# A change to a kernel

A Trainium2 kernel in Tile for eight cores. Each change is traced through the code before it is run; then its result is given, and at the end why.

## The inputs

From the reference program:

~~~python
kernel_name = 'mk_adaln_d1_jaxref_r4_f8030c'
_drawn_inputs = setup_float32
def setup_float32(seed: int=0):
    np.random.seed(seed)
    _w = jnp.asarray
    def _L0_attn_setup():
        import jax, jax.numpy as jnp
        import numpy as np
        BATCH, SEQ, D_MODEL, D_STATE = (4, 1024, 512, 256)
        key = jax.random.key(0)
        kx, kb, kc = jax.random.split(key, 3)
        x = jax.random.normal(kx, (BATCH, SEQ, D_MODEL), dtype=jnp.float32)
        B = jax.random.normal(kb, (D_STATE, D_MODEL), dtype=jnp.float32) * 0.01
        C = jax.random.normal(kc, (D_MODEL, D_STATE), dtype=jnp.float32) * 0.01
        D = jnp.zeros((D_MODEL,), dtype=jnp.float32)
        return {'x': x, 'B': B, 'C': C, 'D': D}
    _L0_attn_in = _L0_attn_setup()
    def _L0_ffn_setup():
        import jax, jax.numpy as jnp
        import numpy as np
        E = 8
        K = 2
        DIM = 512
        INTER = 352
        N_SHARED = 2
        STD = 0.02
        key = jax.random.key(0)
        ks = jax.random.split(key, 9)
        B, S = (2, 512)
        return {'x': jax.random.normal(ks[0], (B, S, DIM), dtype=jnp.float32), 'gate_w': jax.random.normal(ks[1], (E, DIM), dtype=jnp.float32) * STD, 'router_bias': jnp.zeros((E,), dtype=jnp.float32), 'W1': jax.random.normal(ks[2], (E, DIM, INTER), dtype=jnp.float32) * STD, 'W3': jax.random.normal(ks[3], (E, DIM, INTER), dtype=jnp.float32) * STD, 'W2': jax.random.normal(ks[4], (E, INTER, DIM), dtype=jnp.float32) * STD, 'sw1': jax.random.normal(ks[5], (N_SHARED * INTER, DIM), dtype=jnp.float32) * STD, 'sw3': jax.random.normal(ks[6], (N_SHARED * INTER, DIM), dtype=jnp.float32) * STD, 'sw2': jax.random.normal(ks[7], (DIM, N_SHARED * INTER), dtype=jnp.float32) * STD}
    _L0_ffn_in = _L0_ffn_setup()
    _L0_c = _w((lambda *s: np.random.randn(*s).astype(np.float32) * 0.05)(1, 512))
    _L0_wmod = _w((lambda *s: np.random.randn(*s).astype(np.float32) * 0.05)(512, 6 * 512) * 512 ** (-0.5))
    _d = {'L0_attn_x': _L0_attn_in['x'], 'L0_attn_B': _L0_attn_in['B'], 'L0_attn_C': _L0_attn_in['C'], 'L0_attn_D': _L0_attn_in['D'], 'L0_ffn_gate_w': _L0_ffn_in['gate_w'], 'L0_ffn_router_bias': _L0_ffn_in['router_bias'], 'L0_ffn_W1': _L0_ffn_in['W1'], 'L0_ffn_W3': _L0_ffn_in['W3'], 'L0_ffn_W2': _L0_ffn_in['W2'], 'L0_ffn_sw1': _L0_ffn_in['sw1'], 'L0_ffn_sw3': _L0_ffn_in['sw3'], 'L0_ffn_sw2': _L0_ffn_in['sw2'], 'L0_c': _L0_c, 'L0_wmod': _L0_wmod}
    _x0 = _d['L0_attn_x']
    _d['L0_attn_x'] = jax.random.normal(jax.random.fold_in(jax.random.key(0), 1), (1, 2048, 512), dtype=_x0.dtype)
    del _x0
    return _d
def setup_float32(seed=0):
    import zlib
    import numpy as np
    out = dict(_drawn_inputs(seed))
    spreads = {'L0_attn_D': (0.0, 0.325), 'L0_ffn_router_bias': (0.0, 0.8)}
    factors = {'L0_attn_B': 6.532,
     'L0_attn_C': 6.521,
     'L0_ffn_gate_w': 8.0,
     'L0_ffn_W1': 7.96,
     'L0_ffn_W3': 7.806,
     'L0_ffn_W2': 7.794,
     'L0_ffn_sw1': 3.999,
     'L0_ffn_sw3': 3.911,
     'L0_ffn_sw2': 3.904}
    for name, (base, spread) in spreads.items():
        noise = np.random.default_rng([zlib.crc32(name.encode()), seed]).standard_normal(out[name].shape)
        drawn = base * np.exp(spread * noise) if base else spread * noise
        out[name] = jnp.asarray(drawn.astype(out[name].dtype))
    for name, factor in factors.items():
        out[name] = (out[name] * factor).astype(out[name].dtype)
    return out
def setup_inputs():
    return {k: jnp.asarray(v).astype(jnp.bfloat16) for k, v in setup_float32(0).items()}
~~~

## The kernel

This version passes the check below. Lines that stand in the diff are not repeated here, as marked.

~~~python
from concourse import mybir
import concourse.bass as bass
BF = mybir.dt.bfloat16
F32 = mybir.dt.float32
I32 = mybir.dt.int32
ACT = mybir.ActivationFunctionType
ALU = mybir.AluOpType
PE = mybir.EngineType.PE
G8 = [list(range(8))]
T = 256
D = 512
E = 8
HID = 352
SH = 704
MO = (0, 128, 224)
def input_shard_spec():
    every = ("core_a", "core_b", "hbm")
    return {"L0_attn_x": (None, every, None), "L0_wmod": (None, every)}
def kernel(tc, ins, outs):
    nc = tc.nc
    v, s, g, pe = nc.vector, nc.scalar, nc.gpsimd, nc.tensor
# ... lines 22 to 87 stand in the diff
        s.activation(sg[:], c_sb[:], ACT.Sigmoid)
# ... lines 89 to 221 stand in the diff
        maskb = K.tile([128, 2, E], BF, name="maskb")
        gates = K.tile([128, 2, E], F32, name="gates")
        gateb = K.tile([128, 2, E], BF, name="gateb")
        den = K.tile([128, 2], F32, name="den")
        posm = K.tile([128, 2, E], F32, name="posm")
        posb = K.tile([128, 2, E], BF, name="posb")
# ... lines 228 to 391 stand in the diff
~~~

## The check

Each version is built for the chip and then run in the instruction-level simulator with its race detector on. The run must end, and the outputs must be finite and agree with the reference within bounds. A version can fail by a data race, a semaphore race, a deadlock, NaN or inf, wrong values, a read of memory that it has not written, or a refusal by the build. The simulator fills memory that was never written with NaN and refuses most reads of bytes that still belong to an earlier tile. Tile gives a tile its slot at its first write; tiles of one tag take their slots in the order in which the code first writes them, while other ready work may be reordered; a deadlock over slots is found when the kernel is built.

## Change 1, to the kernel above

~~~diff
--- before.py
+++ after.py
@@ -22,66 +22,55 @@
     out = outs[0]
     with (
         tc.sbuf_pool(name="keep", bufs=1) as K,
-        tc.sbuf_pool(name="work", bufs=3) as W,
+        tc.sbuf_pool(name="work", bufs=4) as W,
+        tc.psum_pool(name="ps", bufs=1) as PS,
     ):
-        p1_cm = tc.sbuf_pool(name="first", bufs=1)
-        P1 = p1_cm.__enter__()
-        ps_cm = tc.psum_pool(name="ps", bufs=8)
-        PS = ps_cm.__enter__()
-        def bank(shape, dt=F32):
-            return PS.tile(shape, dt, name="bank", tag="bank")
+        banks = [PS.tile([128, 512], F32, name=f"bank{i}") for i in range(8)]
+        def f2(i):
+            return banks[i][:].rearrange("p (i f) -> p i f", i=2)
+        def b4(i):
+            return banks[i][:].bitcast(BF).rearrange("p (c f) -> p c f", c=4)
         c_sb = K.tile([128, 4], BF, name="c_sb")
-        wm = P1.tile([128, 4, 384], BF, name="wm")
-        x_sb = P1.tile([128, 2, D], BF, name="x_sb")
-        b_sb = P1.tile([128, 2, D], BF, name="b_sb")
-        cc_sb = P1.tile([128, 4, 256], BF, name="cc_sb")
-        d_sb = K.tile([128, 4], BF, name="d_sb")
-        gw_sb = P1.tile([8, D], BF, name="gw_sb")
+        wm = K.tile([128, 4, 384], BF, name="wm")
+        x_sb = K.tile([128, 2, D], BF, name="x_sb")
+        b_sb = K.tile([128, 2, D], BF, name="b_sb")
+        cc_sb = K.tile([128, 4, 256], BF, name="cc_sb")
+        d_row = K.tile([4, 128], BF, name="d_row")
+        gw_sb = K.tile([8, D], BF, name="gw_sb")
         rb_bc = K.tile([128, E], BF, name="rb_bc")
-        sw1 = P1.tile([128, 6, D], BF, name="sw1")
-        sw3 = P1.tile([128, 6, D], BF, name="sw3")
-        sw2 = P1.tile([128, 4, SH], BF, name="sw2")
+        sw1 = K.tile([128, 6, D], BF, name="sw1")
+        sw3 = K.tile([128, 6, D], BF, name="sw3")
+        sw2 = K.tile([128, 4, SH], BF, name="sw2")
         w1 = [K.tile([128, 4, HID], BF, name=f"w1_{e}") for e in range(E)]
         w3 = [K.tile([128, 4, HID], BF, name=f"w3_{e}") for e in range(E)]
         w2 = [K.tile([128, 3, D], BF, name=f"w2_{e}") for e in range(E)]
-        nc.sync.dma_start(out=wm[:], in_=ins["L0_wmod"][:, :].rearrange("(p k) n -> p k n", k=4))
-        s.dma_start(out=c_sb[:], in_=ins["L0_c"][0].rearrange("(p k) -> p k", k=4))
-        nc.sync.dma_start(out=x_sb[:], in_=ins["L0_attn_x"][0].rearrange("(a p) d -> p a d", p=128))
-        s.dma_start(out=b_sb[:], in_=ins["L0_attn_B"][:, :].rearrange("(a p) d -> p a d", p=128))
-        nc.sync.dma_start(out=cc_sb[:], in_=ins["L0_attn_C"][:, :].rearrange("(a p) d -> p a d", p=128))
-        s.dma_start(out=gw_sb[:], in_=ins["L0_ffn_gate_w"][:, :])
-        nc.sync.dma_start(out=d_sb[:], in_=ins["L0_attn_D"][:].rearrange("(c p) -> p c", p=128))
-        s.dma_start(out=rb_bc[:], in_=ins["L0_ffn_router_bias"][:].rearrange("(o e) -> o e", o=1).partition_broadcast(128) if False else ins["L0_ffn_router_bias"][:].unsqueeze(0).to_broadcast([128, E]))
-        for t, n in ((sw1, "L0_ffn_sw1"), (sw3, "L0_ffn_sw3")):
-            nc.sync.dma_start(out=t[:, 0:5, :], in_=ins[n][0:640, :].rearrange("(a p) d -> p a d", p=128))
-            nc.sync.dma_start(out=t[0:64, 5, :], in_=ins[n][640:704, :])
-        nc.sync.dma_start(out=sw2[:], in_=ins["L0_ffn_sw2"][:, :].rearrange("(a p) h -> p a h", p=128))
-        for e in range(E):
-            nc.sync.dma_start(out=w1[e][:], in_=ins["L0_ffn_W1"][e].rearrange("(c p) h -> p c h", p=128))
-            nc.sync.dma_start(out=w3[e][:], in_=ins["L0_ffn_W3"][e].rearrange("(c p) h -> p c h", p=128))
-        for e in range(E):
-            g.memset(w2[e][0:32, 2, :], 0.0)
-            nc.sync.dma_start(out=w2[e][:, 0:2, :], in_=ins["L0_ffn_W2"][e, 0:256, :].rearrange("(c p) d -> p c d", p=128))
-            nc.sync.dma_start(out=w2[e][32:128, 2, :], in_=ins["L0_ffn_W2"][e, 256:352, :])
         ident = K.tile([128, 128], BF, name="ident")
-        identf = P1.tile([128, 128], F32, name="identf")
         ones = K.tile([128, 128], BF, name="ones")
-        onesf = P1.tile([128, 128], F32, name="onesf")
-        d_f = K.tile([128, 4], F32, name="d_f")
-        v.tensor_copy(d_f[:], d_sb[:])
         upper = K.tile([128, 128], BF, name="upper")
         iota_r = K.tile([128, 256], BF, name="iota_r")
         iota_c = K.tile([128, 2], F32, name="iota_c")
         mhalf = K.tile([128, 2], F32, name="mhalf")
+        warm = K.tile([128, 2], F32, name="warm")
+        s.dma_start(out=c_sb[:], in_=ins["L0_c"][0].rearrange("(p k) -> p k", k=4))
+        nc.sync.dma_start(out=wm[:], in_=ins["L0_wmod"][:, :].rearrange("(p k) n -> p k n", k=4))
+        v.memset(warm[:], 0.0)
+        s.activation(warm[:, 0:1], warm[:, 1:2], ACT.Sigmoid)
+        nc.sync.dma_start(out=x_sb[:], in_=ins["L0_attn_x"][0].rearrange("(a p) d -> p a d", p=128))
+        nc.sync.dma_start(out=b_sb[:], in_=ins["L0_attn_B"][:, :].rearrange("(a p) d -> p a d", p=128))
+        nc.sync.dma_start(out=cc_sb[:], in_=ins["L0_attn_C"][:, :].rearrange("(a p) d -> p a d", p=128))
+        s.dma_start(out=gw_sb[:], in_=ins["L0_ffn_gate_w"][:, :])
+        s.dma_start(out=d_row[:], in_=ins["L0_attn_D"][:].rearrange("(c p) -> c p", p=128))
+        s.dma_start(out=rb_bc[:], in_=ins["L0_ffn_router_bias"][:].unsqueeze(0).to_broadcast([128, E]))
+        v.memset(ident[:], 0.0)
+        g.affine_select(out=ident[:], in_=ident[:], compare_op=ALU.not_equal, fill=1.0, base=0, pattern=[[-1, 128]], channel_multiplier=1)
         v.memset(ones[:], 1.0)
-        v.memset(onesf[:], 1.0)
         v.memset(mhalf[:], -0.5)
-        g.memset(identf[:], 0.0)
-        g.affine_select(out=identf[:], in_=identf[:], compare_op=ALU.not_equal, fill=1.0, base=0, pattern=[[-1, 128]], channel_multiplier=1)
-        v.tensor_copy(ident[:], identf[:])
         g.affine_select(out=upper[:], in_=ones[:], compare_op=ALU.is_gt, fill=0.0, base=0, pattern=[[1, 128]], channel_multiplier=-1)
         g.iota(iota_r[:], pattern=[[1, 256]], base=1, channel_multiplier=0, allow_small_or_imprecise_dtypes=True)
         g.iota(iota_c[:], pattern=[[128, 2]], base=1, channel_multiplier=1, allow_small_or_imprecise_dtypes=True)
+        v.memset(banks[0][:], 0.0)
+        for e in range(E):
+            v.memset(w2[e][0:32, 2, :], 0.0)
         sg = K.tile([128, 4], F32, name="sg")
         scf = K.tile([128, 4], F32, name="scf")
         sc = K.tile([128, 4, 2], BF, name="sc")
@@ -89,133 +78,209 @@
         v.tensor_tensor(scf[:], sg[:], c_sb[:], ALU.mult)
         v.tensor_copy(sc[:, :, 0], scf[:])
         v.tensor_tensor(sc[:, :, 1], scf[:], sc[:, :, 0], ALU.subtract)
-        mp = bank([128, 3, 2])
+        mp = banks[0][:, 0:6].rearrange("p (q i) -> p q i", i=2)
         for q in range(3):
             for k in range(4):
                 pe.matmul(mp[:, q, :], wm[:, k, q * 128:(q + 1) * 128], sc[:, k, :], start=(k == 0), stop=(k == 3))
         mine = K.tile([128, 3], F32, name="mine")
         mods = K.tile([128, 8, 3], F32, name="mods")
-        v.tensor_reduce(mine[:], mp[:], mybir.AxisListType.X, ALU.add)
+        got = v.tensor_reduce(mine[:], mp[:], mybir.AxisListType.X, ALU.add)
         with tc.collective(replica_groups=G8, shared_outs=[mods[:]], sems=1) as cc:
             (recv,) = cc.sems
             inc = cc.remote_dma_broadcast_einops(mods[:], mine[:], remote_sem=recv, repeat="R p f -> S p R f")
             cc.wait_inc(recv, inc, acquire=[mods[:]])
+        def stats(src, j, st, mv, rstd, nmr):
+            v.bn_stats(st[:, j, :], src)
+            v.bn_aggr(mv[:, j, :], st[:, j, :])
+            v.tensor_scalar(rstd[:, j:j + 1], mv[:, j, 1:2], 1e-5, None, ALU.add)
+            g.tensor_tensor(rstd[:, j:j + 1], rstd[:, j:j + 1], mhalf[:, j:j + 1], ALU.pow)
+            v.scalar_tensor_tensor(nmr[:, j:j + 1], mv[:, j, 0:1], -1.0, rstd[:, j:j + 1], ALU.mult, ALU.mult)
+        def norm(src, j, mv, rstd, nmr, full, hi, lo):
+            v.tensor_scalar(hi[:, j, :], src, mv[:, j, 0:1], rstd[:, j:j + 1], ALU.subtract, ALU.mult)
+            s.activation(full[:, j, :], src, ACT.Identity, bias=nmr[:, j:j + 1], scale=rstd[:, j:j + 1])
+            return v.tensor_tensor(lo[:, j, :], full[:, j, :], hi[:, j, :], ALU.subtract)
+        st1 = K.tile([128, 2, 6], F32, name="st1")
+        mv1 = K.tile([128, 2, 2], F32, name="mv1")
+        rs1 = K.tile([128, 2], F32, name="rs1")
+        nm1 = K.tile([128, 2], F32, name="nm1")
+        xf = K.tile([128, 2, D], F32, name="xf")
+        xhi = K.tile([128, 2, D], BF, name="xhi")
+        xlo = K.tile([128, 2, D], BF, name="xlo")
+        for j in range(2):
+            stats(x_sb[:, j, :], j, st1, mv1, rs1, nm1)
+        for j in range(2):
+            hold = norm(x_sb[:, j, :], j, mv1, rs1, nm1, xf, xhi, xlo)
+        def after(dma, inst):
+            tc.add_manual_dep(dma.ins, inst.ins.name, mybir.DependencyInfo(mybir.DependencyClass.Sync, mybir.DependencyReason.DATA), reason="the broadcast first")
+        first = True
+        for t, n in ((sw1, "L0_ffn_sw1"), (sw3, "L0_ffn_sw3")):
+            q = nc.sync.dma_start(out=t[:, 0:5, :], in_=ins[n][0:640, :].rearrange("(a p) d -> p a d", p=128))
+            if first:
+                after(q, hold)
+                first = False
+            nc.sync.dma_start(out=t[0:64, 5, :], in_=ins[n][640:704, :])
+        nc.sync.dma_start(out=sw2[:], in_=ins["L0_ffn_sw2"][:, :].rearrange("(a p) h -> p a h", p=128))
+        for e in range(E):
+            nc.sync.dma_start(out=w1[e][:], in_=ins["L0_ffn_W1"][e].rearrange("(c p) h -> p c h", p=128))
+            nc.sync.dma_start(out=w3[e][:], in_=ins["L0_ffn_W3"][e].rearrange("(c p) h -> p c h", p=128))
+        for e in range(E):
+            nc.sync.dma_start(out=w2[e][:, 0:2, :], in_=ins["L0_ffn_W2"][e, 0:256, :].rearrange("(c p) d -> p c d", p=128))
+            nc.sync.dma_start(out=w2[e][32:128, 2, :], in_=ins["L0_ffn_W2"][e, 256:352, :])
+        def flip(i, src, js=(0, 1)):
+            pt = b4(i)
+            for j in js:
+                for c in range(4):
+                    pe.transpose(pt[:, c, j * 128:(j + 1) * 128], src[:, j, c * 128:(c + 1) * 128], ident[:])
+            return pt
+        bT = K.tile([128, 4, 256], BF, name="bT")
+        s.copy(bT[:], flip(1, b_sb))
+        cT = K.tile([128, 2, D], BF, name="cT")
+        pt = banks[2][:].bitcast(BF).rearrange("p (n d) -> p n d", n=2)
+        for n in range(2):
+            for c in range(4):
+                pe.transpose(pt[:, n, c * 128:(c + 1) * 128], cc_sb[:, c, n * 128:(n + 1) * 128], ident[:])
+        v.tensor_copy(cT[:], pt)
+        gwT = K.tile([128, 4, E], BF, name="gwT")
+        d_f = K.tile([128, 4], F32, name="d_f")
+        pt = banks[0][:, 16:64].bitcast(BF)
+        for c in range(4):
+            pe.transpose(pt[:, c * E:(c + 1) * E], gw_sb[:, c * 128:(c + 1) * 128], ident[0:8, 0:8])
+        v.tensor_copy(gwT[:], pt[:, 0:32].rearrange("p (c e) -> p c e", c=4))
+        pe.transpose(pt[:, 32:36], d_row[:], ident[0:4, 0:4])
+        v.tensor_copy(d_f[:], pt[:, 32:36])
+        dD = K.tile([128, 4, 128], BF, name="dD")
+        for c in range(4):
+            v.tensor_scalar(dD[:, c, :], ident[:], d_f[:, c:c + 1], None, ALU.mult)
+        xhiT = K.tile([128, 4, T], BF, name="xhiT")
+        xloT = K.tile([128, 4, T], BF, name="xloT")
+        xcT = K.tile([128, 4, T], BF, name="xcT")
+        s.copy(xhiT[:], flip(3, xhi))
+        v.tensor_copy(xloT[:], flip(4, xlo))
+        parts = (xhiT, xloT, xcT)
+        pr = f2(5)
+        def pre(i):
+            for n in range(2):
+                for c in range(4):
+                    pe.matmul(pr[:, n, :], bT[:, c, n * 128:(n + 1) * 128], parts[i][:, c, :], start=(i == 0 and c == 0 and n == 0), stop=(i == 2 and c == 3), skip_group_check=True)
+        def skip(i):
+            for j in range(2):
+                for c in range(4):
+                    pe.matmul(banks[6 + j][:, c * 128:(c + 1) * 128], parts[i][:, c, j * 128:(j + 1) * 128], dD[:, c, :], start=(i == 0 and c == 0), stop=False, skip_group_check=True)
+        for i in range(2):
+            pre(i)
+        for i in range(2):
+            skip(i)
         m6 = mods[:].rearrange("p r f -> p (r f)").rearrange("p (j c) -> p j c", c=4)
-        one_c = K.tile([128, 2, 4], F32, name="one_c")
+        for c in range(4):
+            if c % 2 == 0:
+                v.tensor_scalar(xcT[:, c, :], xhiT[:, c, :], m6[:, 1, c:c + 1], m6[:, 0, c:c + 1], ALU.mult, ALU.add)
+            else:
+                s.activation(xcT[:, c, :], xhiT[:, c, :], ACT.Identity, bias=m6[:, 0, c:c + 1], scale=m6[:, 1, c:c + 1])
+        pre(2)
+        skip(2)
         sgn = K.tile([128, 2, 4], F32, name="sgn")
         gab = K.tile([128, 2, 4], F32, name="gab")
-        v.tensor_scalar(one_c[:], m6[:, 1::3, :], 1.0, None, ALU.add)
+        gh = K.tile([128, 2, 2, 4], BF, name="gh")
         v.tensor_scalar(sgn[:], m6[:, 2::3, :], 0.0, 2.0, ALU.is_ge, ALU.mult)
         v.scalar_tensor_tensor(gab[:], m6[:, 2::3, :], -1.0, m6[:, 2::3, :], ALU.mult, ALU.max)
         v.tensor_scalar(gab[:], gab[:], 0.25, None, ALU.max)
         v.scalar_tensor_tensor(gab[:], sgn[:], -1.0, gab[:], ALU.add, ALU.mult)
-        def norm(src_j, j, stats, mv, rstd, full, hi, lo):
-            v.bn_stats(stats[:, j, :], src_j)
-            v.bn_aggr(mv[:, j, :], stats[:, j, :])
-            v.tensor_scalar(rstd[:, j:j + 1], mv[:, j, 1:2], 1e-5, None, ALU.add)
-            g.tensor_tensor(rstd[:, j:j + 1], rstd[:, j:j + 1], mhalf[:, j:j + 1], ALU.pow)
-            v.tensor_scalar(full[:, j, :], src_j, mv[:, j, 0:1], rstd[:, j:j + 1], ALU.subtract, ALU.mult)
-            s.copy(hi[:, j, :], full[:, j, :])
-            v.tensor_tensor(lo[:, j, :], full[:, j, :], hi[:, j, :], ALU.subtract)
-        def flip(dst, src, copy):
-            pt = bank([128, 4, T], BF)
-            for j in range(2):
-                for c in range(4):
-                    pe.transpose(pt[:, c, j * 128:(j + 1) * 128], src[:, j, c * 128:(c + 1) * 128], ident[:])
-            if dst is not None:
-                copy(dst[:], pt[:])
-            return pt
-        st1 = K.tile([128, 2, 6], F32, name="st1")
-        mv1 = K.tile([128, 2, 2], F32, name="mv1")
-        rs1 = K.tile([128, 2], F32, name="rs1")
-        xf = P1.tile([128, 2, D], F32, name="xf")
-        xhi = P1.tile([128, 2, D], BF, name="xhi")
-        xlo = P1.tile([128, 2, D], BF, name="xlo")
-        for j in range(2):
-            norm(x_sb[:, j, :], j, st1, mv1, rs1, xf, xhi, xlo)
-        bT = P1.tile([128, 4, 256], BF, name="bT")
-        flip(bT, b_sb, s.copy)
-        gwT = K.tile([128, 4, E], BF, name="gwT")
-        pt = bank([128, 4, E], BF)
-        for c in range(4):
-            pe.transpose(pt[:, c, :], gw_sb[:, c * 128:(c + 1) * 128], ident[0:8, 0:8])
-        v.tensor_copy(gwT[:], pt[:])
-        cT = P1.tile([128, 2, D], BF, name="cT")
-        pt = bank([128, 2, D], BF)
+        v.tensor_copy(gh[:, 0], gab[:])
+        v.tensor_tensor(gh[:, 1], gab[:], gh[:, 0], ALU.subtract)
+        g_bc = K.tile([128, 2, D], F32, name="g_bc")
+        def spread(i, bk):
+            for c in range(4):
+                for h in range(2):
+                    pe.matmul(banks[bk][:, c * 128:(c + 1) * 128], gh[:, h, i, c:c + 1].to_broadcast([128, 128]), ident[:], start=(h == 0), stop=(h == 1))
+            s.copy(g_bc[:, i, :], banks[bk][:])
+        spread(0, 1)
+        one_c = K.tile([128, 4], F32, name="one_c")
+        v.tensor_scalar(one_c[:], m6[:, 4, :], 1.0, None, ALU.add)
+        gmf = K.tile([128, 4, E], F32, name="gmf")
+        gm = K.tile([128, 2, 4, E], BF, name="gm")
+        sbp = K.tile([128, 2, 4], BF, name="sbp")
+        v.tensor_tensor(gmf[:], gwT[:], one_c[:].unsqueeze(2).to_broadcast([128, 4, E]), ALU.mult)
+        v.tensor_copy(gm[:, 0], gmf[:])
+        v.tensor_tensor(gm[:, 1], gmf[:], gm[:, 0], ALU.subtract)
+        v.tensor_copy(sbp[:, 0, :], m6[:, 3, :])
+        v.tensor_tensor(sbp[:, 1, :], m6[:, 3, :], sbp[:, 0, :], ALU.subtract)
+        stf = K.tile([128, 2, T], F32, name="stf")
+        shi = K.tile([128, 2, T], BF, name="shi")
+        slo = K.tile([128, 2, T], BF, name="slo")
         for n in range(2):
-            for c in range(4):
-                pe.transpose(pt[:, n, c * 128:(c + 1) * 128], cc_sb[:, c, n * 128:(n + 1) * 128], ident[:])
-        v.tensor_copy(cT[:], pt[:])
-        dD = P1.tile([128, 4, 128], BF, name="dD")
-        for c in range(4):
-            v.tensor_scalar(dD[:, c, :], ident[:], d_f[:, c:c + 1], None, ALU.mult)
-        xhiT = P1.tile([128, 4, T], BF, name="xhiT")
-        xloT = P1.tile([128, 4, T], BF, name="xloT")
-        xcT = P1.tile([128, 4, T], BF, name="xcT")
-        flip(xhiT, xhi, s.copy)
-        flip(xloT, xlo, v.tensor_copy)
-        def modulated(dst, src, mul, add):
-            for c in range(4):
-                if c % 2 == 0:
-                    v.tensor_scalar(dst[:, c, :], src[:, c, :], mul[:, c:c + 1], add[:, c:c + 1], ALU.mult, ALU.add)
-                else:
-                    s.activation(dst[:, c, :], src[:, c, :], ACT.Identity, bias=add[:, c:c + 1], scale=mul[:, c:c + 1])
-        modulated(xcT, xhiT, m6[:, 1, :], m6[:, 0, :])
-        parts = (xhiT, xloT, xcT)
-        g_bc = K.tile([128, 2, D], F32, name="g_bc")
-        dg = P1.tile([128, 2, 4, 128], F32, name="dg")
-        for i in range(2):
-            p = bank([128, D])
-            for c in range(4):
-                v.tensor_scalar(dg[:, i, c, :], identf[:], gab[:, i, c:c + 1], None, ALU.mult)
-                pe.matmul(p[:, c * 128:(c + 1) * 128], onesf[:], dg[:, i, c, :], start=True, stop=True)
-            s.copy(g_bc[:, i, :], p[:])
-        stf = P1.tile([128, 2, T], F32, name="stf")
-        shi = P1.tile([128, 2, T], BF, name="shi")
-        slo = P1.tile([128, 2, T], BF, name="slo")
-        for n in range(2):
-            p = bank([128, T])
-            for i in range(3):
-                for c in range(4):
-                    pe.matmul(p[:], bT[:, c, n * 128:(n + 1) * 128], parts[i][:, c, :], start=(i == 0 and c == 0), stop=(i == 2 and c == 3))
-            s.activation(stf[:, n, :], p[:], ACT.Tanh)
+            s.activation(stf[:, n, :], pr[:, n, :], ACT.Tanh)
             v.tensor_copy(shi[:, n, :], stf[:, n, :])
             v.tensor_tensor(slo[:, n, :], stf[:, n, :], shi[:, n, :], ALU.subtract)
         x1 = K.tile([128, 2, D], F32, name="x1")
         st2 = K.tile([128, 2, 6], F32, name="st2")
         mv2 = K.tile([128, 2, 2], F32, name="mv2")
         rs2 = K.tile([128, 2], F32, name="rs2")
-        x2f = P1.tile([128, 2, D], F32, name="x2f")
-        x2hi = P1.tile([128, 2, D], BF, name="x2hi")
-        x2lo = P1.tile([128, 2, D], BF, name="x2lo")
-        for j in range(2):
-            p = bank([128, D])
+        nm2 = K.tile([128, 2], F32, name="nm2")
+        x2f = xf
+        x2hi = xhi
+        x2lo = xlo
+        for j in range(2):
+            for n in range(2):
+                for i, st in enumerate((shi, slo)):
+                    pe.matmul(banks[6 + j][:], st[:, n, j * 128:(j + 1) * 128], cT[:, n, :], start=False, stop=(i == 1 and n == 1), skip_group_check=True)
+        spread(1, 2)
+        for j in range(2):
+            v.tensor_tensor(x1[:, j, :], banks[6 + j][:], g_bc[:, 0, :], ALU.mult)
+            v.tensor_tensor(x1[:, j, :], x1[:, j, :], x_sb[:, j, :], ALU.add)
+            stats(x1[:, j, :], j, st2, mv2, rs2, nm2)
+            norm(x1[:, j, :], j, mv2, rs2, nm2, x2f, x2hi, x2lo)
+        swT = []
+        it = 0
+        SWB = (1, 2, 3, 4)
+        for i, t in enumerate((sw1, sw3)):
+            tT = K.tile([128, 4, SH], BF, name=f"swT{i}")
+            for c in range(4):
+                pt = banks[SWB[it % 4]][:].bitcast(BF)
+                for a in range(6):
+                    hp = 128 if a < 5 else 64
+                    pe.transpose(pt[:, a * 128:a * 128 + hp], t[0:hp, a, c * 128:(c + 1) * 128], ident[0:hp, 0:hp])
+                (v.tensor_copy if it % 2 else s.copy)(tT[:, c, :], pt[:, 0:SH])
+                it += 1
+            swT.append(tT)
+        sw2T = K.tile([128, 6, D], BF, name="sw2T")
+        for a in range(0, 6, 2):
+            pt = banks[SWB[it % 4]][:].bitcast(BF).rearrange("p (i d) -> p i d", i=2)
+            for i in range(2):
+                hp = 128 if a + i < 5 else 64
+                for c in range(4):
+                    pe.transpose(pt[0:hp, i, c * 128:(c + 1) * 128], sw2[:, c, (a + i) * 128:(a + i) * 128 + hp], ident[:])
+            if a < 4:
+                s.copy(sw2T[:, a:a + 2, :], pt)
+            else:
+                v.tensor_copy(sw2T[:, 4, :], pt[:, 0, :])
+                v.tensor_copy(sw2T[0:64, 5, :], pt[0:64, 1, :])
+            it += 1
+        h2T = K.tile([128, 4, T], BF, name="h2T")
+        x2hiT = xhiT
+        x2loT = xloT
+        pt = flip(5, x2hi)
+        for c in range(4):
+            if c % 2 == 0:
+                v.tensor_scalar(h2T[:, c, :], pt[:, c, :], one_c[:, c:c + 1], m6[:, 3, c:c + 1], ALU.mult, ALU.add)
+            else:
+                s.activation(h2T[:, c, :], pt[:, c, :], ACT.Identity, bias=m6[:, 3, c:c + 1], scale=one_c[:, c:c + 1])
+        v.tensor_copy(x2hiT[:], pt)
+        s.copy(x2loT[:], flip(6, x2lo))
+        scores = K.tile([128, 2, E], F32, name="scores")
+        lg = banks[0][:, 64:64 + 16].rearrange("p (j e) -> p j e", j=2)
+        for j in range(2):
             tj = slice(j * 128, (j + 1) * 128)
-            for i in range(3):
-                for c in range(4):
-                    pe.matmul(p[:, c * 128:(c + 1) * 128], parts[i][:, c, tj], dD[:, c, :], start=(i == 0 and c == 0), stop=False, skip_group_check=True)
-            for i, st in enumerate((shi, slo)):
-                for n in range(2):
-                    pe.matmul(p[:], st[:, n, tj], cT[:, n, :], start=False, stop=(i == 1 and n == 1), skip_group_check=True)
-            v.tensor_tensor(x1[:, j, :], p[:], g_bc[:, 0, :], ALU.mult)
-            v.tensor_tensor(x1[:, j, :], x1[:, j, :], x_sb[:, j, :], ALU.add)
-            norm(x1[:, j, :], j, st2, mv2, rs2, x2f, x2hi, x2lo)
-        h2T = K.tile([128, 4, T], BF, name="h2T")
-        x2hiT = P1.tile([128, 4, T], BF, name="x2hiT")
-        x2loT = P1.tile([128, 4, T], BF, name="x2loT")
-        x2cT = P1.tile([128, 4, T], BF, name="x2cT")
-        pt = flip(x2hiT, x2hi, s.copy)
-        modulated(h2T, pt, one_c[:, 1, :], m6[:, 3, :])
-        flip(x2loT, x2lo, v.tensor_copy)
-        modulated(x2cT, x2hiT, m6[:, 4, :], m6[:, 3, :])
-        parts2 = (x2hiT, x2loT, x2cT)
-        scores = K.tile([128, 2, E], F32, name="scores")
-        p = bank([128, 2, E])
-        for j in range(2):
-            for i in range(3):
-                for c in range(4):
-                    pe.matmul(p[:, j, :], parts2[i][:, c, j * 128:(j + 1) * 128], gwT[:, c, :], start=(i == 0 and c == 0), stop=(i == 2 and c == 3))
-        s.activation(scores[:], p[:], ACT.Sigmoid)
+            ops = []
+            for c in range(4):
+                ops += [(sbp[:, h, c:c + 1].to_broadcast([128, 128]), gwT[:, c, :]) for h in range(2)]
+            for c in range(4):
+                ops += [(x2hiT[:, c, tj], gm[:, 0, c, :]), (x2hiT[:, c, tj], gm[:, 1, c, :])]
+            for c in range(4):
+                ops += [(x2loT[:, c, tj], gm[:, 0, c, :])]
+            for q, (l, r) in enumerate(ops):
+                pe.matmul(lg[:, j, :], l, r, start=(q == 0), stop=(q == len(ops) - 1))
+        s.activation(scores[:], lg, ACT.Sigmoid)
+        s.activation(warm[:, 0:1], scores[:, 0, 0:1], ACT.Silu)
         sel = K.tile([128, 2, E], F32, name="sel")
         top = K.tile([128, 2, 8], F32, name="top")
         mask = K.tile([128, 2, E], F32, name="mask")
@@ -228,164 +293,157 @@
         v.tensor_tensor(sel[:], scores[:], rb_bc[:].unsqueeze(1).to_broadcast([128, 2, E]), ALU.add)
         for j in range(2):
             v.max(top[:, j, :], sel[:, j, :])
+        for j in range(2):
             v.tensor_scalar(mask[:, j, :], sel[:, j, :], top[:, j, 1:2], None, ALU.is_ge)
         v.tensor_copy(maskb[:], mask[:])
+        p = banks[0][:, 96:112].rearrange("p (j e) -> p j e", j=2)
+        pc = banks[0][:, 128:136]
+        for j in range(2):
+            pe.matmul(pc, ones[:], maskb[:, j, :], start=(j == 0), stop=(j == 1))
+        pe.matmul(p[:, 0, :], upper[:], maskb[:, 0, :], start=True, stop=True)
+        pe.matmul(p[:, 1, :], ones[:], maskb[:, 0, :], start=True, stop=False)
+        pe.matmul(p[:, 1, :], upper[:], maskb[:, 1, :], start=False, stop=True)
+        cnt = K.tile([1, 3, E], I32, name="cnt")
+        cntf = K.tile([1, 2, E], F32, name="cntf")
+        v.tensor_scalar(cnt[:, 0, :], pc[0:1, :], 1.0, None, ALU.max)
+        v.scalar_tensor_tensor(posm[:], p, 1.0, mask[:], ALU.add, ALU.mult)
+        for i, lim in enumerate((0.0, 128.0)):
+            v.tensor_scalar(cntf[:, i, :], pc[0:1, :], lim, 255.0, ALU.is_gt, ALU.mult)
+        v.tensor_scalar(cnt[:, 1:3, :], cntf[:], 1.0, None, ALU.add)
+        v.tensor_copy(posb[:], posm[:])
         v.tensor_tensor(gates[:], scores[:], mask[:], ALU.mult)
         v.tensor_reduce(den[:], gates[:], mybir.AxisListType.X, ALU.add)
         v.tensor_scalar(den[:], den[:], 1e-12, None, ALU.max)
         v.reciprocal(den[:], den[:])
         for j in range(2):
             v.tensor_scalar(gateb[:, j, :], gates[:, j, :], den[:, j:j + 1], None, ALU.mult)
-        p = bank([128, 2, E])
-        pe.matmul(p[:, 0, :], upper[:], maskb[:, 0, :], start=True, stop=True)
-        pe.matmul(p[:, 1, :], ones[:], maskb[:, 0, :], start=True, stop=False)
-        pe.matmul(p[:, 1, :], upper[:], maskb[:, 1, :], start=False, stop=True)
-        v.scalar_tensor_tensor(posm[:], p[:], 1.0, mask[:], ALU.add, ALU.mult)
-        v.tensor_copy(posb[:], posm[:])
-        pc = bank([128, E])
-        for j in range(2):
-            pe.matmul(pc[:], ones[:], maskb[:, j, :], start=(j == 0), stop=(j == 1))
-        cnt = K.tile([1, 2, E], I32, name="cnt")
-        cntf = K.tile([1, E], F32, name="cntf")
-        v.tensor_scalar(cnt[:, 0, :], pc[0:1, :], 1.0, None, ALU.max)
-        v.tensor_scalar(cntf[:], pc[0:1, :], 128.0, 255.0, ALU.is_gt, ALU.mult)
-        v.tensor_scalar(cnt[:, 1, :], cntf[:], 1.0, None, ALU.add)
-        _, regs = nc.values_load_multi_w_load_instructions(
-            cnt[:].rearrange("o a e -> o (a e)"), engines=(PE,), min_val=1, max_val=256,
-            skip_runtime_bounds_check_because="clamped to 1..256 on the Vector engine: a count of 256 tokens, or 1 / 256")
-        n_sh, y_sh = [], []
-        for e in range(E):
-            a, b = pe.shape_register(e), pe.shape_register(E + e)
-            pe.move_shape([a, b], [[(1, regs[e])], [(1, regs[E + e])]])
-            n_sh.append(a)
-            y_sh.append(b)
-        PT = K.tile([128, 2, E, 256], BF, name="PT")
-        for e in range(E):
-            for j in range(2):
-                v.tensor_scalar(PT[:, j, e, :], iota_r[:], posm[:, j, e:e + 1], None, ALU.is_equal)
-        posbc = P1.tile([128, E, T], BF, name="posbc")
-        for e2 in range(4):
-            p = bank([128, 2, T])
-            for i in range(2):
-                for j in range(2):
-                    pe.matmul(p[:, i, j * 128:(j + 1) * 128], posb[:, j, 2 * e2 + i:2 * e2 + i + 1].to_broadcast([128, 128]), ident[:], start=True, stop=True)
-            s.copy(posbc[:, 2 * e2:2 * e2 + 2, :], p[:])
-        S = K.tile([128, 2, E, T], BF, name="S")
-        for j in range(2):
-            v.tensor_scalar(S[:, j], posbc[:], iota_c[:, j:j + 1], None, ALU.is_equal)
-        gslot = K.tile([128, E, 2], F32, name="gslot")
-        p = bank([128, E, 2])
-        for e in range(E):
-            for j in range(2):
-                for i in range(2):
-                    pe.matmul(p[:, e, j:j + 1], PT[:, i, e, j * 128:(j + 1) * 128], gateb[:, i, e:e + 1], start=(i == 0), stop=(i == 1))
-        v.tensor_copy(gslot[:], p[:])
         h2 = K.tile([128, 2, D], BF, name="h2")
-        pt = bank([128, 2, D], BF)
+        pt = banks[7][:].bitcast(BF).rearrange("p (j d) -> p j d", j=2)
         for j in range(2):
             for c in range(4):
                 pe.transpose(pt[:, j, c * 128:(c + 1) * 128], h2T[:, c, j * 128:(j + 1) * 128], ident[:])
-        v.tensor_copy(h2[:], pt[:])
-        swT = []
-        for i, t in enumerate((sw1, sw3)):
-            tT = P1.tile([128, 4, SH], BF, name=f"swT{i}")
-            for c in range(4):
-                pt = bank([128, SH], BF)
-                for a in range(6):
-                    hp = 128 if a < 5 else 64
-                    pe.transpose(pt[:, a * 128:a * 128 + hp], t[0:hp, a, c * 128:(c + 1) * 128], ident[0:hp, 0:hp])
-                (v.tensor_copy if c % 2 else s.copy)(tT[:, c, :], pt[:])
-            swT.append(tT)
-        sw2T = K.tile([128, 6, D], BF, name="sw2T")
-        for a in range(6):
-            hp = 128 if a < 5 else 64
-            pt = bank([128, D], BF)
-            for c in range(4):
-                pe.transpose(pt[0:hp, c * 128:(c + 1) * 128], sw2[:, c, a * 128:a * 128 + hp], ident[:])
-            (v.tensor_copy if a % 2 else s.copy)(sw2T[0:hp, a, :], pt[0:hp, :])
+        s.copy(h2[:], pt)
         ss = K.tile([128, 6, T], BF, name="ss")
         for a in range(6):
             hp = 128 if a < 5 else 64
-            p = bank([128, 2, T])
+            p = f2(1 + a)
             for i in range(2):
                 for c in range(4):
                     pe.matmul(p[0:hp, i, :], swT[i][:, c, a * 128:a * 128 + hp], h2T[:, c, :], start=(c == 0), stop=(c == 3))
             sl = W.tile([128, T], BF, name="sl")
             s.activation(sl[0:hp, :], p[0:hp, 0, :], ACT.Silu)
             v.tensor_tensor(ss[0:hp, a, :], sl[0:hp, :], p[0:hp, 1, :], ALU.mult)
-        ps_cm.__exit__(None, None, None)
-        p1_cm.__exit__(None, None, None)
-        p2_cm = tc.sbuf_pool(name="second", bufs=1, reuse_waits="tile")
-        P2 = p2_cm.__enter__()
-        se = [P2.tile([128, 3, 256], BF, name=f"se{e}") for e in range(E)]
-        ps_cm = tc.psum_pool(name="psa", bufs=1, reuse_waits="tile")
-        PS = ps_cm.__enter__()
-        pg = [PS.tile([128, 2, 256], F32, name=f"pg{i}") for i in range(4)]
-        ph = [PS.tile([128, 2, 256], F32, name=f"ph{i}") for i in range(4)]
-        for p in pg + ph:
-            v.memset(p[:], 0.0)
-        it = 0
+        _, regs = nc.values_load_multi_w_load_instructions(
+            cnt[:].rearrange("o a e -> o (a e)"), engines=(PE,), min_val=1, max_val=256,
+            skip_runtime_bounds_check_because="clamped to 1..256 on the Vector engine: a count of 256 tokens, or 1 / 256")
+        shp = []
+        for i in range(3 * E):
+            a = pe.shape_register(i)
+            pe.move_shape([a], [[(1, regs[i])]])
+            shp.append(a)
+        n_sh, y_sh = shp[0:E], (shp[E:2 * E], shp[2 * E:])
+        PT = K.tile([128, 2, E, 256], BF, name="PT")
         for e in range(E):
-            hg = W.tile([128, 4, 256], BF, name="hg")
+            for j in range(2):
+                v.tensor_scalar(PT[:, j, e, :], iota_r[:], posm[:, j, e:e + 1], None, ALU.is_equal)
+        accs = (7, 0)
+        def shared2(dh):
+            for a in range(6):
+                hp = 128 if a < 5 else 64
+                for t in range(2):
+                    pe.matmul(f2(accs[dh])[:, t, :], ss[0:hp, a, t * 128:(t + 1) * 128], sw2T[0:hp, a, dh * 256:dh * 256 + 256], start=(a == 0 and t == 0), stop=False, skip_group_check=True)
+        posbc = xf[:].rearrange("p j d -> p (j d)").bitcast(BF).rearrange("p (e t) -> p e t", e=E)
+        for e2 in range(4):
+            p = f2(1 + e2)
+            for i in range(2):
+                for j in range(2):
+                    pe.matmul(p[:, i, j * 128:(j + 1) * 128], posb[:, j, 2 * e2 + i:2 * e2 + i + 1].to_broadcast([128, 128]), ident[:], start=True, stop=True)
+            s.copy(posbc[:, 2 * e2:2 * e2 + 2, :], p)
+        S = K.tile([128, 2, E, T], BF, name="S")
+        gslot = K.tile([128, E, 2], F32, name="gslot")
+        se = []
+        for t in (sw1, sw3):
+            flat = t[:].rearrange("p a d -> p (a d)")
+            se += [flat[:, i * 768:(i + 1) * 768].rearrange("p (m n) -> p m n", m=3) for i in range(4)]
+        hgs = {}
+        M = {"it": 0}
+        def gather(e):
+            hg = hgs[e] = W.tile([128, 4, 256], BF, name="hg")
             for c2 in range(2):
-                p = pg[2 * (e % 2) + c2]
+                p = f2(2 * (e % 2) + c2)
                 for i in range(2):
                     c = 2 * c2 + i
                     for j in range(2):
                         pe.matmul(p[:, i, :].shape_from_register(n_sh[e]), h2[:, j, c * 128:(c + 1) * 128], PT[:, j, e, :].shape_from_register(n_sh[e]), start=(j == 0), stop=(j == 1))
-                (v.tensor_copy if c2 else s.copy)(hg[:, 2 * c2:2 * c2 + 2, :], p[:])
+                (v.tensor_copy if c2 else s.copy)(hg[:, 2 * c2:2 * c2 + 2, :], p)
+        def expand(e):
+            hg = hgs[e]
             for m in range(3):
-                p = ph[it % 4]
-                it += 1
+                p = f2(4 + M["it"] % 3)
+                M["it"] += 1
                 for i, w in enumerate((w1, w3)):
                     for c in range(4):
                         pe.matmul(p[:, i, :].shape_from_register(n_sh[e]), w[e][:, c, MO[m]:MO[m] + 128], hg[:, c, :].shape_from_register(n_sh[e]), start=(c == 0), stop=(c == 3))
                 sl = W.tile([128, 256], BF, name="sl")
                 s.activation(sl[:], p[:, 0, :], ACT.Silu)
                 v.tensor_tensor(se[e][:, m, :], sl[:], p[:, 1, :], ALU.mult)
-        ps_cm.__exit__(None, None, None)
-        ps_cm = tc.psum_pool(name="psb", bufs=1, reuse_waits="tile")
-        PS = ps_cm.__enter__()
-        py = [[PS.tile([128, 256], F32, name=f"py{i}{j}") for j in range(2)] for i in range(2)]
-        for i in range(2):
-            v.memset(py[i][1][:], 0.0)
-        for dh in range(2):
+        with tc.manual_schedule(engines={PE}):
+            shared2(0)
+            gather(0)
+            for e in range(E):
+                if e + 1 < E:
+                    gather(e + 1)
+                expand(e)
+                if e == 3:
+                    p = banks[7][:, 0:16]
+            shared2(1)
+        for j in range(2):
+            v.tensor_scalar(S[:, j], posbc, iota_c[:, j:j + 1], None, ALU.is_equal)
+        ys = {}
+        YB = (2, 3, 4, 5, 6)
+        def contract(dh, e):
             ds = slice(dh * 256, dh * 256 + 256)
-            acc = [PS.tile([128, 256], F32, name=f"acc{dh}{t}") for t in range(2)]
-            for a in range(6):
-                hp = 128 if a < 5 else 64
+            y = ys[dh, e] = W.tile([128, 2, 256], BF, name="y")
+            p = f2(YB[(dh * E + e) % len(YB)])
+            for j in range(2):
+                for k in range(3):
+                    pe.matmul(p[:, j, :].shape_from_register(y_sh[j][e]), se[e][:, k, j * 128:(j + 1) * 128], w2[e][:, k, ds].shape_from_register(y_sh[j][e]), start=(k == 0), stop=(k == 2))
+                if j:
+                    v.tensor_scalar(y[:, j, :], p[:, j, :], gslot[:, e, j:j + 1], None, ALU.mult)
+                else:
+                    s.activation(y[:, j, :], p[:, j, :], ACT.Copy, scale=gslot[:, e, j:j + 1])
+        def combine(dh, e):
+            y = ys.pop((dh, e))
+            for j in range(2):
                 for t in range(2):
-                    pe.matmul(acc[t][:], ss[0:hp, a, t * 128:(t + 1) * 128], sw2T[0:hp, a, ds], start=(a == 0), stop=False, skip_group_check=True)
-            for e in range(E):
-                y = W.tile([128, 2, 256], BF, name="y")
-                for j in range(2):
-                    p = py[e % 2][j]
-                    for k in range(3):
-                        rhs = w2[e][:, k, ds]
-                        o = p[:]
-                        if j:
-                            rhs, o = rhs.shape_from_register(y_sh[e]), o.shape_from_register(y_sh[e])
-                        pe.matmul(o, se[e][:, k, j * 128:(j + 1) * 128], rhs, start=(k == 0), stop=(k == 2))
-                    if j:
-                        v.tensor_scalar(y[:, j, :], p[:], gslot[:, e, j:j + 1], None, ALU.mult)
-                    else:
-                        s.activation(y[:, j, :], p[:], ACT.Copy, scale=gslot[:, e, j:j + 1])
-                for j in range(2):
-                    for t in range(2):
-                        rhs, o = y[:, j, :], acc[t][:]
-                        if j:
-                            rhs, o = rhs.shape_from_register(y_sh[e]), o.shape_from_register(y_sh[e])
-                        pe.matmul(o, S[:, j, e, t * 128:(t + 1) * 128], rhs, start=False, stop=(e == 7 and j == 1), skip_group_check=True)
-            fin = P2.tile([128, 2, 256], BF, name=f"fin{dh}")
+                    pe.matmul(f2(accs[dh])[:, t, :].shape_from_register(y_sh[j][e]), S[:, j, e, t * 128:(t + 1) * 128], y[:, j, :].shape_from_register(y_sh[j][e]), start=False, stop=(e == 7 and j == 1), skip_group_check=True)
+        def send(dh):
+            ds = slice(dh * 256, dh * 256 + 256)
+            fin = K.tile([128, 2, 256], BF, name=f"fin{dh}")
             for t in range(2):
                 tmp = W.tile([128, 256], F32, name="tmp")
-                v.tensor_tensor(tmp[:], acc[t][:], g_bc[:, 1, ds], ALU.mult)
+                v.tensor_tensor(tmp[:], f2(accs[dh])[:, t, :], g_bc[:, 1, ds], ALU.mult)
                 v.tensor_tensor(fin[:, t, :], tmp[:], x1[:, t, ds], ALU.add)
-            every = P2.tile([128, 8, 2, 256], BF, name=f"every{dh}")
+            every = K.tile([128, 8, 2, 256], BF, name=f"every{dh}")
             with tc.collective(replica_groups=G8, shared_outs=[every[:]], sems=1) as cc:
                 (recv,) = cc.sems
                 inc = cc.remote_dma_broadcast_einops(every[:], fin[:], remote_sem=recv, repeat="R p t f -> S p R t f")
                 cc.wait_inc(recv, inc, acquire=[every[:]])
             nc.sync.dma_start(out=out[0, :, ds].rearrange("(r t p) d -> p (r t) d", r=8, p=128), in_=every[:].rearrange("p r t d -> p (r t) d"))
-        ps_cm.__exit__(None, None, None)
-        p2_cm.__exit__(None, None, None)
+        with tc.manual_schedule(engines={PE}):
+            p = banks[1][:, 0:16].rearrange("p (e j) -> p e j", j=2)
+            for e in range(E):
+                for j in range(2):
+                    for i in range(2):
+                        pe.matmul(p[:, e, j:j + 1], PT[:, i, e, j * 128:(j + 1) * 128], gateb[:, i, e:e + 1], start=(i == 0), stop=(i == 1))
+            v.tensor_copy(gslot[:], p)
+            steps = [(dh, e) for dh in range(2) for e in range(E)]
+            AHEAD = 3
+            for st in steps[:AHEAD]:
+                contract(*st)
+            for i, st in enumerate(steps):
+                if i + AHEAD < len(steps):
+                    contract(*steps[i + AHEAD])
+                combine(*st)
+                if st[1] == E - 1:
+                    send(st[0])
~~~

### Trace

1. Hunks in order.
   - Hunk 1: pools become `keep` (bufs=1), `work` (3→4 bufs) and eight PSUM tiles `banks[0..7]`. `d_row` replaces `d_sb`; `warm` is added; `identf` and `onesf` go; the `w2` memsets move to Vector and the weight loads move later.
   - Hunk 2: `mp` lies in bank 0; new `stats`/`norm`; `after(q, hold)`; fixed banks for transposes, `pr` (5) and the attention output (6, 7); a new gate broadcast `gh`/`spread`; router logits through `gm`/`sbp`.
   - Hunk 3: counts become `cnt[1,3,E]` with 24 shape registers; `posbc` aliases `xf`; `se` aliases `sw1`/`sw3`; gather, expand, contract and combine run under `manual_schedule` for PE; `fin` and `every` move to `K`.

2. Does SBUF hold it? Bytes per partition, running:
   - wm, x, b, cc, d_row, gw: 10496. sw1, sw3, sw2: 28416. w1, w3, w2 (22528+22528+24576): 98048. ident, ones, upper, iota_r: 99328.
   - xf, xhi, xlo: 107520. bT, cT, dD: 112640. The three xT tiles: 118784. g_bc: 122880. stf, shi, slo: 126976. x1: 131072.
   - swT pair: 142336. sw2T: 148480. h2T, h2: 152576. ss: 155648. PT, S: 172032. fin: 174080. every: 190464.
   - Work: 4·(2048+512+1024+1024)=18432, giving 208896. The small tiles at 32-byte steps come to 1952, giving 210848.
   - The Trainium skill's SBUF page puts about 208 KiB (212992) as usable. It fits by about 2,000 bytes, a narrow margin.

3. PSUM: eight tiles of 2 KiB fill all eight banks exactly, and no other PSUM tile exists. Closed.

4. Is every bank written before a partial write followed by a whole read? The old `v.memset(p[:], 0.0)` on `pg`, `ph` and `py` is gone.
   - Bank 0 has `v.memset(banks[0][:], 0.0)`. Banks 1, 3 and 4 get `flip`: 4×256 bf16, all 2 KiB. Bank 2 gets cT (2×512 bf16). Bank 5 gets `pr`, 2×256 F32. Banks 6 and 7 get `skip`, 512 F32.
   - So every word exists before `gather`. Stale words left as two bf16 read as F32 take sign and exponent from a finite bf16, so they are finite and of similar size. Bank 6 partitions 64–127, which `ss` at a=5 skips, hold x2lo transposes, also finite.

5. Accumulation bits. The Trainium skill's PSUM page says a start clears bits for the whole bank, and later writes without it overwrite where clear.
   - `pre`: start only at i=0, n=0, c=0. The n=1 half then overwrites at i=0 and adds at i=1 and 2.
   - `skip`: start at c=0 of i=0; c=1..3 overwrite. The state matmuls, start=False, add over all 512 columns.
   - `shared2`: start at a=0, t=0; t=1 overwrites, and a=1..5 add.
   - Does a later start hit an open group? Bank 7 sees none after `shared2(0)`. Bank 0 is used by gather(0,2,4,6); `shared2(1)` stands after expand(7), and `contract` uses only banks 2–6. `gslot` uses bank 1.
   - In bank 0, `mp`, the transposes, `lg`, `pc` and `p` follow one another, and each group ends before the next starts. TensorE writes to one bank keep queue order.

6. `contract` puts j=0 and j=1 in one bank: matmul j=0, activation reads j=0, then matmul j=1 starts. Can PE write while Scalar reads? Tile serializes pairs of two engines on one bank of a tensor, so j=1 waits for the read. The j=1 start clears only bits; j=0 is already complete.

7. `y` slots, 4 bufs, AHEAD=3: contract 0, 1, 2; at i=0 contract 3, making four live, then combine 0. At i=1 contract 4 takes the slot combine 0 released. At i=12, contract 15; i=13..15 only combine. PE's fixed order matches, so no cycle. Five `YB` banks rotate in step. `hg`: gather(e+1) before expand(e), two live of four. `sl` and `tmp` are short-lived.

8. Aliases.
   - `posbc`: xf is 4096 bytes = 8×256 bf16; its last earlier reader is the second `norm`, and its values come from `posb` afterwards.
   - `se`: sw1 flattened is 3072 elements = 4×768. Its transposes read it earlier, and `se` writes all three m over 128 partitions before `contract`, covering the never-loaded `sw1[64:128,5]`.
   - `x2hiT=xhiT` overwrites after `pre`/`skip`; these are the same tiles, so tracking applies.

9. Garbage slots. `hg` past the count is never multiplied, as both operands use `n_sh`. `se` past the count is silu(stale)·stale, finite. Those rows of y take gslot 0, since PT is zero there. A count of 0 gives `y_sh[0]`=1 column: cnt row 1 is 0·255+1; row 2 uses 128. The indices `shp[E:2E]` and `shp[2E:]` match rows 1 and 2.

10. Arithmetic.
   - Gate: `gh` broadcast as stationary with `ident` gives out[m,n]=gh[n]; hi plus lo restores gab to about 16 bits.
   - Logits: sbp·gw + (x2hi+x2lo)·gw(1+m4), against the old x2hi+x2lo+(x2hi·m4+m3) on gw. These agree, the x2lo·m4 term being added.
   - `one_c` now holds only m6[4]+1, and h2T uses `one_c[:, c]`, correctly. `norm` makes `full` as x·rstd−mean·rstd and `lo` as full−hi, so rounding of `hi` is compensated.

11. New operands. `d_row[4,128]` transposes with a 4×4 identity to [128,4]; even counts and 4-byte aligned starts satisfy the transpose rule. Affine_select and pow on GpSimd touch SBUF only. The `w2` memset covers partitions 0–31 while the DMA writes 32–127 of chunk 2. `warm` is set before its activation.

12. `after`: does the held sw1 load block something it needs? `hold` needs x_sb, loaded earlier on the same queue, and `mhalf`. In neither reading of the edge does a cycle close, because sw1 and `hold` share no other path.

13. Collectives: `mods` and both `every` tiles have their own bytes in `K`, never reused, so a remote write from an earlier core hits nothing live. The waits `cc.wait_inc(... acquire=...)` are kept per collective. The removed `reuse_waits` pools have no reuse left to guard.

14. Registers: 24 values and `pe.shape_register(0..23)` on PE, against 16 before. The Trainium skill does not say how many exist; this stays open.

15. Forecast. The riskiest new accesses are the whole-bank reads after partial writes, closed by the full-bank transposes and `v.memset(banks[0][:], 0.0)`. The remaining doubt is a build refusal over the narrow SBUF margin or shape registers. No fault was found, so a pass is expected.

Verdict before the run: it passes the check (chance of passing: 77 in 100).

### Result

The version passed the check.

## Why change 1 passed

A near version read memory that it had not written, or went out of bounds:

~~~text
concourse.bass_interp.WorkerFailure: Worker process crashed during simulation: 1 (exit code 1), 2 (exit code 1), 3 (exit code 1), 4 (exit code 1), 5 (exit code 1), 6 (exit code 1), 7 (exit code 1), 8 (exit code 1)
Worker 1 raised RuntimeError: Attempt to read data for psum tensor bank0_103 (id: 1) accessed memory that's partially uninitialized
(The other workers' errors are in this exception's `raised`, and on stderr.)
~~~

From that version to this one:

~~~diff
--- before.py
+++ after.py
@@ -69,4 +69,5 @@
         g.iota(iota_r[:], pattern=[[1, 256]], base=1, channel_multiplier=0, allow_small_or_imprecise_dtypes=True)
         g.iota(iota_c[:], pattern=[[128, 2]], base=1, channel_multiplier=1, allow_small_or_imprecise_dtypes=True)
+        v.memset(banks[0][:], 0.0)
         for e in range(E):
             v.memset(w2[e][0:32, 2, :], 0.0)
@@ -161,5 +162,5 @@
             for n in range(2):
                 for c in range(4):
-                    pe.matmul(pr[:, n, :], bT[:, c, n * 128:(n + 1) * 128], parts[i][:, c, :], start=(i == 0 and c == 0), stop=(i == 2 and c == 3), skip_group_check=True)
+                    pe.matmul(pr[:, n, :], bT[:, c, n * 128:(n + 1) * 128], parts[i][:, c, :], start=(i == 0 and c == 0 and n == 0), stop=(i == 2 and c == 3), skip_group_check=True)
         def skip(i):
             for j in range(2):
@@ -351,5 +352,5 @@
                 hp = 128 if a < 5 else 64
                 for t in range(2):
-                    pe.matmul(f2(accs[dh])[:, t, :], ss[0:hp, a, t * 128:(t + 1) * 128], sw2T[0:hp, a, dh * 256:dh * 256 + 256], start=(a == 0), stop=False, skip_group_check=True)
+                    pe.matmul(f2(accs[dh])[:, t, :], ss[0:hp, a, t * 128:(t + 1) * 128], sw2T[0:hp, a, dh * 256:dh * 256 + 256], start=(a == 0 and t == 0), stop=False, skip_group_check=True)
         posbc = xf[:].rearrange("p j d -> p (j d)").bitcast(BF).rearrange("p (e t) -> p e t", e=E)
         for e2 in range(4):
~~~

The easiest place to break is the first full-width read of bank 0. Before `gather(0)`, that bank receives only narrow strips: `mp` in words 0:6, two sets of transposes at the start of `[:, 16:64]`, `lg` in 64:80, `p` in 96:112 and `pc` in 128:136. `gather(0)` then writes `p[:, i, :].shape_from_register(n_sh[e])`, only as many columns of each 256-column half as expert 0 has tokens. `(v.tensor_copy if c2 else s.copy)(hg[:, 2 * c2:2 * c2 + 2, :], p)`, a Scalar copy for this bank, nevertheless reads all 512 words.

The line that keeps this right is `v.memset(banks[0][:], 0.0)`. The near version lacks it, and its message says a read of `bank0_103` met "partially uninitialized" memory. The message does not name the reader; it is likely that copy, since the earlier reads of the bank take only strips that were written. The other two lines of the diff keep a second `start` from clearing the first half's bits; they change which sums are kept, not which words are written, so they do not remove this refusal. Banks 1 to 7 each get a full-bank write earlier (`flip`, the `cT` transposes, `pr`, `skip`), so they need no memset.

In the kernel before the change, `for p in pg + ph: v.memset(p[:], 0.0)` protected the same kind of read. The deciding rule, that a read of never-written PSUM words is refused, comes from the check's description and the message.

The trace in hindsight. The forecast was right. Step 4 decided it: it asked whether every bank is written before a partial write and full read, and named `v.memset(banks[0][:], 0.0)` for bank 0. Recounted: the SBUF total of 210848 bytes with about 2,000 to spare, the 1952 bytes of small tiles, the `y` slots and the 24 shape registers all hold. The pass settles the two open doubts, the narrow SBUF margin and the 24 registers, for the build and simulator; a chip was not run.

To carry over. When memset PSUM tiles are replaced by long-lived shared banks, check for each bank that earlier writes cover every word before a register-shaped matmul is followed by a full-width read.
